# A change to a kernel

A Trainium2 kernel in Tile for eight cores. Each change is traced through the code before it is run; then its result is given, and at the end why.

## The inputs

From the reference program:

~~~python
kernel_name = 'mk_macaron_d1_jaxref_r8_a635c9'
~~~

The reference program's inputs, by name, type and shape, before any split over the cores:

~~~text
L0_attn_x: bfloat16 [4, 512, 128]
L0_attn_W_qkv: bfloat16 [128, 384]
L0_attn_b_qkv: bfloat16 [384]
L0_attn_W_proj: bfloat16 [128, 128]
L0_attn_b_proj: bfloat16 [128]
L0_ffn_Wqkv: bfloat16 [6, 128, 3072]
L0_ffn_q_scale: bfloat16 [6, 64]
L0_ffn_k_scale: bfloat16 [6, 64]
L0_ffn_Wo: bfloat16 [6, 1024, 128]
L0_ffn_ln_g: bfloat16 [6, 128]
L0_ffn_ln_b: bfloat16 [6, 128]
L0_ffn_W1: bfloat16 [6, 128, 682]
L0_ffn_b1: bfloat16 [6, 682]
L0_ffn_W2: bfloat16 [6, 341, 128]
L0_ffn_b2: bfloat16 [6, 128]
~~~

## The kernel

This version passes the check below. Parts that the changes do not touch are left out, as marked.

~~~python
import math
from contextlib import ExitStack
import ml_dtypes
import numpy as np
import concourse.bass as bass
from concourse import mybir
from concourse.libnrt import PhysicalAddress
from concourse.kernels.custom_comms.subchip_allgather import plan
F32 = mybir.dt.float32
BF16 = mybir.dt.bfloat16
ACT = mybir.ActivationFunctionType
ALU = mybir.AluOpType
DEPTH = 6
NEG = -1e30
T = 256
# ... lines 16 to 21 stand in the diff
    return np.ascontiguousarray(a).astype(ml_dtypes.bfloat16)
def _consts():
    p = np.arange(128)
    c = {}
    c["ident"] = np.eye(128)
    c["cmat"] = np.eye(128) - 1.0 / 128
    c["jmat"] = np.full((128, 128), 1.0 / 128)
# ... lines 29 to 37 left out
        for row, sel in ((8, isb), (10, isb), (12, 1 - isb), (14, isb)):
# ... lines 39 to 65 left out
        par.append(np.concatenate([m, ko.reshape(128, 1024)], axis=1))
    return c, np.concatenate(par, axis=0)
def _rot():
# ... lines 69 to 72 left out
    bs = (half + 0.4 * 64) / (1.4 * 64)
    sc = bs[None, :].astype(np.float64) ** ((t - 256) / 16)[:, None]
    tabs = np.stack([np.cos(fr) * sc, np.sin(fr) * sc, np.cos(fr) / sc, np.sin(fr) / sc])
    tabs = tabs.transpose(2, 0, 1).reshape(32, 4, 2, 2, 128)
# ... lines 77 to 83 stand in the diff
        self.refs = {}
    def op(self, eng, dur, fn, reads=(), writes=(), alloc=(), tab=None, mode="f", after=(), low=0.0):
        k = len(self.ops)
        deps = {}
        for nm in reads:
            d = self.last[nm]
            for q in d:
                deps[q] = max(deps.get(q, 0.0), self.lat(self.ops[q]["eng"], eng))
        for nm, lat in after:
            for q in self.last.get(nm, ()):
                deps[q] = max(deps.get(q, 0.0), lat)
        banks = set()
        for nm in list(reads) + list(writes):
            if nm in self.refs:
                banks.add(nm)
        for nm, tag in alloc:
            self.refs[nm] = dict(tag=tag, n=0, bank=None)
# ... lines 101 to 107 stand in the diff
            if nm not in writes:
                self.last[nm] = [k]
        return k
    def join(self, name, parts):
# ... lines 112 to 116 left out
    def run(self, banks, warm):
        ops = self.ops
# ... lines 119 to 123 left out
        prio = [0.0] * n
        for k in range(n - 1, -1, -1):
            prio[k] = ops[k]["dur"] + max((l + prio[q] for q, l in succ[k]), default=0.0) - ops[k]["low"]
        free_at = {t: [(0.0, b) for b in bl] for t, bl in banks.items()}
        eng_free = dict(PE=0.0, ACT=0.0, DVE=0.0, PL=0.0)
        mode, tab = "f", "L"
# ... lines 130 to 134 left out
        while rdy:
            best = None
            cand = []
            for k, t in rdy.items():
# ... lines 139 to 141 left out
                if o["alloc"]:
# ... lines 143 to 145 left out
                    for tag, c in need.items():
                        if len(free_at[tag]) < c:
                            ok = False
                            break
                        st = max(st, sorted(z[0] for z in free_at[tag])[c - 1])
                if not ok:
# ... lines 152 to 162 stand in the diff
            if e == "PE":
# ... lines 164 to 181 stand in the diff
                ft, b = lst.pop(0)
                free_at[tag] = lst
                self.refs[nm]["bank"] = b
            fin = st + o["dur"]
# ... lines 186 to 192 stand in the diff
                if left[nm] == 0:
                    r = self.refs[nm]
                    free_at[r["tag"]].append((rel[nm], r["bank"]))
            for q, l in succ[k]:
                o2 = ops[q]
                o2["t"] = max(o2.get("t", 0.0), fin + l)
# ... lines 199 to 205 left out
def kernel(tc, ins, outs):
    nc = tc.nc
    with ExitStack() as es:
        cp = es.enter_context(tc.sbuf_pool(name="const", bufs=1))
        wk = es.enter_context(tc.sbuf_pool(name="work", bufs=2))
        ps = es.enter_context(tc.psum_pool(name="psum", bufs=1))
        _build(tc, nc, ins, outs, cp, wk, ps)
def _build(tc, nc, ins, outs, cp, wk, ps):
# ... lines 214 to 220 stand in the diff
        PE.matmul(out, lhsT, rhs, start=start, stop=stop, skip_group_check=True)
    def pe(cols):
        return cols * 0.00051 + 0.003
    def act(cols, psum=True):
        return (cols + (61 if psum else 112)) / 1200.0
    def dve(cols, acc=1):
        return 0.066 + cols / 960.0 / acc
# ... lines 228 to 234 left out
    call = np.concatenate([cst[k] for k in order], axis=1)
# ... lines 236 to 238 left out
    csb = cp.tile([128, early], BF16, name="csb")
# ... lines 240 to 245 left out
    for st in range(2):
        nc.sync.dma_start(out=xtm[:, st, :], in_=x_in[bass.ds(nc.s_assert_within(pid >> 1, 0, 3, skip_runtime_bounds_check_because="pid is below 8"), 1), st, bass.ds(pid & 1, 1)].rearrange("b q p c -> (b q p) c"))
    nc.scalar.dma_start(out=csb[:], in_=cdram[:, 0:early])
    rk, rv, rx, rm = {}, {}, {}, {}
    for st in range(2):
# ... lines 251 to 263 left out
        off, n = offs[k]
        return csb[:, off:off + n] if off < early else csb2[:, off - early:off - early + n]
    ident, cmat, jmat, jblk = C("ident"), C("cmat"), C("jmat"), C("jblk")
# ... lines 267 to 269 left out
    one = cp.tile([128, 1], BF16, name="one")
# ... lines 271 to 279 left out
    vt = []
# ... lines 281 to 284 left out
    wraw, wv, wo, w2, w1r = [], [], [], [], []
    def load(l):
        t = wk.tile([128, 2048], BF16, name="wraw", tag="wraw", bufs=2)
        nc.sync.dma_start(out=t[:], in_=ins["L0_ffn_Wqkv"][l][:, 0:2048])
        wraw.append(t)
        t = cp.tile([128, 1024], BF16, name=f"wv{l}")
        nc.sync.dma_start(out=t[:], in_=ins["L0_ffn_Wqkv"][l][:, 2048:3072])
        wv.append(t)
# ... lines 293 to 299 stand in the diff
        nc.sync.dma_start(out=t[:, 0:2, :], in_=ins["L0_ffn_W2"][l][0:256, :].rearrange("(c p) n -> p c n", p=128))
        nc.sync.dma_start(out=t[0:85, 2, :], in_=ins["L0_ffn_W2"][l][256:341, :])
        w2.append(t)
# ... lines 303 to 317 left out
    tabs, b1t, w1g, wqk = {}, {}, {}, {}
    MC = [(0, 128), (128, 128), (256, 85)]
# ... lines 320 to 324 left out
    vec = cp.tile([128, 3, 6], F32, name="vec")
# ... lines 326 to 331 left out
    sps = banks["o"][1][:, 0:24].rearrange("p (a l) -> p a l", a=4)
    for i in range(4):
        mm(sps[:, i, :], srep[0:6, i].rearrange("l r f -> l (r f)"), ident[0:6, 0:6])
    svec = cp.tile([128, 4, 6], F32, name="svec")
    V.tensor_copy(svec[:], sps)
    snv = cp.tile([128, 4, 6], F32, name="snv")
# ... lines 338 to 344 stand in the diff
        for s in range(2):
# ... lines 346 to 357 stand in the diff
        def f1():
            bp = S(nm)
            for i in range(6):
                off, n = MC[i % 3]
                off += 341 * (i // 3)
                mm(bp[0:n, i:i + 1], w1r[l][:, off:off + n], lnb[:, l:l + 1], True, False)
                mm(bp[0:n, i:i + 1], b1all[0:6, off:off + n], ident[0:6, l:l + 1], False, True)
        def f2():
            bp = S(nm)
# ... lines 367 to 377 stand in the diff
                for s in range(2):
# ... lines 379 to 388 stand in the diff
    def send_next(cc, sem, st, dsts, src):
        for arm in tc.SwitchCoreId([POOL], n=128):
            me = plan(2, 0)[arm.pa.phys]
            if neighbours(me, st)[0]:
                w = me.writes[1 - me.rank]
                pa = PhysicalAddress.from_phys(w.dst)
                dst = dsts[st if me.rank == 0 else 1]
                cc.remote_dma(dst, src, remote_sem=cc.sems[sem + (0 if me.rank == 0 and st == 0 else 1)], pid=pa.pnc, routing_id=pa.rid, dma_engine_mask=w.engines)
    def recv_all(cc, items):
        for arm in tc.SwitchCoreId([POOL], n=128):
            me = plan(2, 0)[arm.pa.phys]
            for sem, dsts in items:
# ... lines 401 to 403 left out
    def swap_pair(cc, sem, dst, src):
        for arm in tc.SwitchCoreId([POOL], n=128):
# ... lines 406 to 408 left out
            cc.remote_dma(dst, src, remote_sem=cc.sems[sem], pid=pa.pnc, routing_id=pa.rid, dma_engine_mask=w.engines)
            cc.wait_inc(cc.sems[sem], 8, acquire=[dst])
    NS = 14
    def semof(call, l, i):
# ... lines 413 to 415 left out
    def msg(cc, call, l, i, st, dsts, src, reads, key):
        S.op("PL", 0.35, lambda: send_next(cc, semof(call, l, i), st, dsts, src()), reads=reads, writes=[f"{key}.{st}"])
    def halo(key, st):
        return [(f"{key}.0", HALO)] if st == 1 else []
    xt = {}
    def newx():
        return wk.tile([128, B], F32, name="x", tag="x", bufs=8)
    def shifted(k, st, xname, h, hkey):
        box = {}
        def f0():
            box["xs"] = wk.tile([128, B], BF16, name="xs", tag="xs", bufs=4)
            V.tensor_copy(box["xs"][0:64, :], xt[xname][0:64, :])
        S.op("DVE", 0.135, f0, reads=[xname], writes=[k + "xs0"])
        S.op("ACT", act(127, False), lambda: A.copy(box["xs"][64:128, 1:B], xt[xname][64:128, 0:B - 1]), reads=[xname, k + "xs0"], writes=[k + "xs1"])
        S.op("DVE", 0.069, lambda: V.tensor_copy(box["xs"][64:128, 0:1], h[64:128, :]), reads=[k + "xs0"], writes=[k + "xs2"], after=halo(hkey, st))
        S.join(k + "xs", [k + "xs0", k + "xs1", k + "xs2"])
# ... lines 432 to 443 stand in the diff
        S.op("ACT", act(n), f2, reads=[k + "v"], writes=[k + "lv"], tab="L")
        def f3():
            box["rs"] = wk.tile([128, n], F32, name="lnrs", tag=f"lnrs{n}")
            A.activation(box["rs"][:], box["lv"][:], ACT.Exp, scale=-0.5)
        S.op("ACT", act(n, False), f3, reads=[k + "lv"], writes=[k + "rs"], tab="L")
        return box
    def attn_layer(cc, call, l, st, xin):
        k = f"a{call}.{l}.{st}."
        kh = f"h{call}.{l}."
# ... lines 453 to 462 stand in the diff
                    V.tensor_copy(d, sr)
            S.op("ACT" if hf else "DVE", act(512) if hf else dve(512), f, reads=[k + f"V{hf}"], writes=[k + f"v{hf}"])
# ... lines 465 to 501 stand in the diff
                    V.tensor_tensor(W[g, "qk"][:, s], W[g, 0][:, s], W[g, 1][:, 1 - s], ALU.add)
            S.op("DVE", 2 * dve(256, 2), f, reads=[kg + "m0", kg + "m1"], writes=[kg + "qk"])
            def f(g=g):
                W[g, "khs"] = wk.tile([128, 2, 32], BF16, name=f"khs{g}", bufs=2)
                G.tensor_copy(W[g, "khs"][:], W[g, "qk"][:, :, 1, B - 32:B])
            S.op("PL", 0.18, f, reads=[kg + "qk"], writes=[kg + "khs"])
# ... lines 508 to 515 left out
            def f(g=g, kg=kg):
                qk = W[g, "qk"]
                for r in range(4):
                    mm(S(kg + f"S{r}")[:, 0:160], ident, msk[st], True, False)
                for s in range(2):
                    for hb in range(2):
                        for r in range(4):
                            pr = slice(32 * r, 32 * r + 32)
                            if hb == 0:
                                mm(S(kg + f"S{r}")[:, 0:128], qk[pr, s, 1, :], qk[pr, s, 0, :], False, s == 1)
# ... lines 526 to 538 stand in the diff
                vh = rv[l, st][:].rearrange("p (h d) -> p h d", h=16)
                for r in range(4):
                    mm(ot[:, r, :], pt[:, r, 0:128], vt[st][:, 4 * g + r, :], r == 0, False)
                for r in range(4):
                    mm(ot[0:32, r, :], pt[:, r, 128:160], vh[:, 4 * g + r, :], False, True)
            S.op("PE", 8 * pe(65) + 0.11, f, reads=[kg + f"pt{r}" for r in range(4)] + [k + "v"], writes=[kg + "O"], alloc=[(kg + "O", "o")], mode="c",
                 after=halo(kh + "v", st))
            def f(g=g, kg=kg):
                W[g, "rd"] = wk.tile([128, 4, 1], F32, name="rd", tag="rd", bufs=4)
                V.reciprocal(W[g, "rd"][:], S(kg + "O")[:, 0:260].rearrange("p (r d) -> p r d", r=4)[:, :, 64:65])
# ... lines 549 to 562 stand in the diff
            S.op("DVE", dve(256, 2), f, reads=[kg + "T"], writes=[kg + "oT"])
# ... lines 564 to 570 stand in the diff
            V.tensor_tensor(xt[xm][:], S(k + "y")[:, 0:B], xt[xin][:], ALU.add)
        S.op("DVE", dve(B), f, reads=[k + "y", xin], writes=[xm])
        msg(cc, call, l, 5, st, [rm[l, 0][64:128, :], rm[l, 1][64:128, :]], lambda: xt[xm][64:128, B - 1:B], [xm], kh + "m")
        return xm
    def ffn_layer(cc, call, l, st, xin):
        k = f"f{call}.{l}.{st}."
        bx = shifted(k, st, xin, rm[l, st], f"h{call}.{l}.m")
        bl = ln(k, [k + "xs"], lambda: bx["xs"][:])
# ... lines 579 to 592 stand in the diff
            for i in range(3):
                n = MC[i][1]
                A.activation(W["gl"][0:n, i, :], S(k + "G")[0:n, B * i:B * i + B], ACT.Gelu, bias=b1t[l][0:n, 3 + i:4 + i])
        S.op("ACT", 3 * act(B), f, reads=[k + "G", f"b1t{l}"], writes=[k + "gl"], tab="G")
        def f():
            for i in range(3):
                n = MC[i][1]
                V.scalar_tensor_tensor(W["u"][0:n, i, :], S(k + "A")[0:n, B * i:B * i + B], b1t[l][0:n, i:i + 1], W["gl"][0:n, i, :], ALU.add, ALU.mult)
        S.op("DVE", 3 * dve(B), f, reads=[k + "A", k + "gl"], writes=[k + "u"])
        def f():
# ... lines 603 to 609 stand in the diff
            V.scalar_tensor_tensor(xt[xo][:], S(k + "z")[:, 0:B], vec[:, 2, l:l + 1], xt[xin][:], ALU.add, ALU.add)
        S.op("DVE", dve(B), f, reads=[k + "z", xin], writes=[xo])
        return xo
    X = [cp.tile([128, B], F32, name=f"X{st}") for st in range(2)]
    def macaron_ffn(cc, call, Xn):
        items = []
        for l in range(DEPTH):
            for i, bufs in [(6, rx), (4, rv), (5, rm)]:
                sl = slice(0, 32) if i == 4 else slice(64, 128)
                items.append((semof(call, l, i), [bufs[l, 0][sl, :], bufs[l, 1][sl, :]]))
            for g in range(4):
                items.append((semof(call, l, g), [rk[l, 0, g][:, 0:64], rk[l, 1, g][:, 0:64]]))
        S.op("PL", 2.0, lambda: recv_all(cc, items), reads=Xn, writes=[f"recv{call}"])
        cur = []
        for st in range(2):
            k = f"n{call}.{st}."
            box = {}
            def f(st=st, box=box):
                box["xb"] = wk.tile([128, B], BF16, name="xb", tag="xb")
                V.tensor_copy(box["xb"][:], X[st][:])
            S.op("DVE", 0.135, f, reads=[Xn[st]], writes=[k + "xb"])
            bl = ln(k, [k + "xb"], lambda box=box: box["xb"][:])
            def f(k=k, bl=bl):
                xt[k + "x"] = newx()
                V.tensor_tensor(xt[k + "x"][:], S(k + "y")[:, 0:B], bl["rs"][:], ALU.mult)
            S.op("DVE", dve(B), f, reads=[k + "y", k + "rs"], writes=[k + "x"])
            cur.append(k + "x")
        for l in range(DEPTH):
            for st in range(2):
                msg(cc, call, l, 6, st, [rx[l, 0][64:128, :], rx[l, 1][64:128, :]], lambda nm=cur[st]: xt[nm][64:128, B - 1:B], [cur[st], f"recv{call}"], f"h{call}.{l}.x")
            if call == 0:
                def f(l=l):
                    if l + 1 < DEPTH:
                        load(l + 1)
                    else:
                        nc.sync.dma_start(out=wag[:], in_=ins["L0_attn_W_qkv"][:, :])
                        nc.sync.dma_start(out=wpj[:], in_=ins["L0_attn_W_proj"][:, :])
                        nc.sync.dma_start(out=bag[:], in_=ins["L0_attn_b_qkv"][:].rearrange("(o n) -> o n", o=1))
                        nc.sync.dma_start(out=bpj[:], in_=ins["L0_attn_b_proj"][:].rearrange("(o n) -> o n", o=1))
                        nc.sync.dma_start(out=csb2[:], in_=cdram[:, early:late])
                S.op("PL", 0.0, f, reads=[cur[0]], writes=[f"load{l + 1}"])
                if l + 1 < DEPTH:
                    S.last[f"wready{l + 1}"] = S.last[f"load{l + 1}"]
            mids = [attn_layer(cc, call, l, st, cur[st]) for st in range(2)]
            if call == 0 and l + 1 < DEPTH:
                S.pending = l + 1
# ... lines 656 to 662 stand in the diff
            nm = f"X{call}.{st}"
            S.op("DVE", dve(B), lambda st=st, c=cur[st]: V.scalar_tensor_tensor(X[st][:], xt[c][:], 0.5, X[st][:], ALU.mult, ALU.add), reads=[cur[st], Xn[st]], writes=[nm])
            out.append(nm)
        return out
    def prep_after(l):
        n0 = len(S.ops)
# ... lines 669 to 673 left out
    def global_attn(cc, Xn):
        dt_, ko_, wp_, br_, kg_, qg_ = {}, {}, {}, {}, {}, {}
        def f():
            dt_["t"] = wk.tile([128, 16, 128], BF16, name="dtab", tag="wraw")
            nc.sync.dma_start(out=dt_["t"][:], in_=cdram[:, late:o].rearrange("p (h c) -> p h c", h=16))
            ko_["t"] = wk.tile([128, 4, 256], BF16, name="kaugo", bufs=1)
            nc.sync.dma_start(out=ko_["t"][:], in_=pdram[bass.ds((pid & 1) * 128, 128), 160:1184].rearrange("p (g c) -> p g c", g=4))
            wp_["t"] = wk.tile([128, 2, 16, 32], BF16, name="wpad", bufs=1)
            G.memset(wp_["t"][:], 0.0)
            G.tensor_copy(wp_["t"][:, :, :, 0:8], wag[:, 0:256].rearrange("k (z h d) -> k z h d", z=2, h=16))
            br_["t"] = wk.tile([1, 2, 16, 32], BF16, name="brow", bufs=1)
            G.memset(br_["t"][:], 0.0)
            G.tensor_copy(br_["t"][:, :, :, 0:8], bag[:, 0:256].rearrange("k (z h d) -> k z h d", z=2, h=16))
        S.op("PL", 4.0, f, reads=[f"a0.{DEPTH - 1}.0.1.khs", f"load{DEPTH}"], writes=["gset"])
        gb = cp.tile([128, 9], F32, name="gb")
        def f():
            bp = S("gbp")
            for z in range(2):
# ... lines 692 to 698 stand in the diff
            k = f"g{st}."
            box = {}
            def f(st=st, box=box):
                box["xb"] = wk.tile([128, B], BF16, name="xb", tag="xb")
                V.tensor_copy(box["xb"][:], X[st][:])
            S.op("DVE", 0.135, f, reads=[Xn[st]], writes=[k + "xb"])
            bl = ln(k, [k + "xb"], lambda box=box: box["xb"][:])
            S.op("DVE", dve(B), lambda st=st, k=k, bl=bl: V.tensor_tensor(xnk[:, B * st:B * st + B], S(k + "y")[:, 0:B], bl["rs"][:], ALU.mult), reads=[k + "y", k + "rs"], writes=[k + "xn"])
        S.join("xnk", ["g0.xn", "g1.xn"])
        S.op("PL", 0.4, lambda: swap_pair(cc, nsem - 2, xno[:], xnk[:]), reads=["xnk"], writes=["xsw"])
# ... lines 709 to 711 left out
        vg = cp.tile([128, 4, 16, 9], BF16, name="vg")
        G.memset(vg[:, :, :, 8:9], 1.0)
        def f():
            kg_["t"] = wk.tile([128, 4, 2, T], BF16, name="kg", tag="wraw")
            qg_["t"] = wk.tile([128, 4, T], BF16, name="qg", bufs=1)
        def proj(z, g, w):
# ... lines 718 to 720 left out
            def f1():
                if not kg_:
                    f()
                dst = qg_["t"][:, g, :] if z == 0 else kg_["t"][:, g, w, :]
                aug = qaug if z == 0 else (kaug[:, g, :] if w == 0 else ko_["t"][:, g, :])
                V.scalar_tensor_tensor(dst, S(nm)[:, 0:T], gb[:, 4 * z + g:4 * z + g + 1], aug, ALU.add, ALU.add)
            S.op("DVE", dve(T), f1, reads=[nm, "gb"], writes=[nm + "s"])
        def vblk(kb):
            nm = f"gv{kb}"
            def f1():
                mm(S(nm)[:, 0:128], xns[kb // 2][:, 128 * (kb % 2):128 * (kb % 2) + 128], wag[:, 256:384], True, False)
                mm(S(nm)[:, 0:128], onerow[:], bag[0:1, 256:384], False, True)
            S.op("PE", 2 * pe(128), f1, reads=[xr[kb // 2], "gset"], writes=[nm], alloc=[(nm, "p")])
            S.op("DVE", dve(128), lambda: V.tensor_copy(vg[:, kb, :, 0:8], S(nm)[:, 0:128].rearrange("p (h d) -> p h d", h=16)), reads=[nm], writes=[nm + "s"])
        first = [True]
        pvn = []
        for w in range(2):
            for g in range(4):
                if w == 0:
                    proj(0, g, 0)
                proj(1, g, w)
# ... lines 742 to 774 stand in the diff
            bx = {}
            def f1(st=st, bx=bx):
                ov = S("og")[:, 144 * st:144 * st + 144].rearrange("p (h d) -> p h d", h=16)
                bx["om"] = wk.tile([128, 128], BF16, name="ogm", tag="ogm")
                rd = wk.tile([128, 16, 1], F32, name="rdg", tag="rdg")
                V.reciprocal(rd[:], ov[:, :, 8:9])
                V.tensor_tensor(bx["om"][:].rearrange("p (h d) -> p h d", h=16), ov[:, :, 0:8], rd[:].to_broadcast([128, 16, 8]), ALU.mult)
            S.op("DVE", 0.55, f1, reads=["og"], writes=[k + "m"])
            S.op("PE", pe(128), lambda k=k, bx=bx: PE.transpose(S(k + "t")[:, 0:64].bitcast(BF16), bx["om"][:], ident), reads=[k + "m"], writes=[k + "t"], alloc=[(k + "t", "p")])
            def f1(k=k, bx=bx):
                bx["oT"] = wk.tile([128, 128], BF16, name="ogT", tag="ogT")
                V.tensor_copy(bx["oT"][:], S(k + "t")[:, 0:64].bitcast(BF16))
            S.op("DVE", 0.14, f1, reads=[k + "t"], writes=[k + "T"])
            S.op("PE", pe(128), lambda k=k, bx=bx: mm(S(k + "y")[:, 0:128], wpj[:], bx["oT"][:]), reads=[k + "T"], writes=[k + "y"], alloc=[(k + "y", "p")])
            S.op("DVE", dve(128), lambda k=k, st=st: V.scalar_tensor_tensor(X[st][:], S(k + "y")[:, 0:128], gb[:, 8:9], X[st][:], ALU.add, ALU.add), reads=[k + "y", Xn[st]], writes=[f"Xg{st}"])
# ... lines 790 to 792 left out
    nsem = (2 if TWO_SETS else 1) * NS * DEPTH + 2
    E = mybir.EngineType
    with tc.collective(replica_groups=[list(range(8))], shared_outs=shared, sems=nsem) as cc, \
            tc.manual_schedule(engines={E.Activation, E.PE, E.DVE}):
        mine = cp.tile([128, 256], BF16, name="mine")
# ... lines 798 to 804 stand in the diff
        Xn = macaron_ffn(cc, 0, ["Xi0", "Xi1"])
        Xn = global_attn(cc, Xn)
        Xn = macaron_ffn(cc, 1, Xn)
        for st in range(2):
            bx = {}
            def f(st=st, bx=bx):
# ... lines 811 to 817 stand in the diff
        cc.wait_inc(cc.sems[nsem - 1], 16, acquire=[every[:]])
    for b in range(4):
        for st in range(2):
            eng = (nc.sync, nc.scalar)[st]
            eng.dma_start(out=outs[0][b, 256 * st:256 * st + 256].rearrange("(q p) c -> p q c", q=2),
                          in_=every[:, 2 * b:2 * b + 2, 128 * st:128 * st + 128])
~~~

## The check

Each version is built for the chip and then run in the instruction-level simulator with its race detector on. The run must end, and the outputs must be finite and agree with the reference within bounds. A version can fail by a data race, a semaphore race, a deadlock, NaN or inf, wrong values, a read of memory that it has not written, or a refusal by the build. The simulator fills memory that was never written with NaN and refuses most reads of bytes that still belong to an earlier tile. Tile gives a tile its slot at its first write; tiles of one tag take their slots in the order in which the code first writes them, while other ready work may be reordered; a deadlock over slots is found when the kernel is built.

## Change 1, to the kernel above

~~~diff
--- before.py
+++ after.py
@@ -16,6 +16,7 @@
 LNEXP = "natural_log_exp_and_others"
 GELU = "gelu_and_others"
 TWO_SETS = False
+VP, FP = "p", "p"
 def input_shard_spec():
     return {}
 def _bf(a):
@@ -77,7 +78,9 @@
     tabs = np.tile(tabs, (4, 1, 1, 1, 1)).transpose(3, 0, 1, 2, 4)
     return np.ascontiguousarray(tabs.reshape(256, 4 * T)).astype(np.float32)
 class Sched:
-    CAP = {"p": 2, "s": 4, "o": 2}
+    dry = False
+    TWAIT = 0.8
+    WIN = 0.06
     LAT = {("PE", "PE"): 0.0, ("DVE", "DVE"): 0.13, ("ACT", "ACT"): 0.15, ("PL", "PL"): 0.05}
     def __init__(self):
         self.ops, self.last = [], {}
@@ -101,7 +104,7 @@
             banks.add(nm)
         for nm in banks:
             self.refs[nm]["n"] += 1
-        self.ops.append(dict(eng=eng, dur=dur, fn=fn, deps=deps, alloc=list(alloc), banks=banks, tab=tab, mode=mode, low=low))
+        self.ops.append(dict(eng=eng, dur=dur, fn=fn, deps=deps, alloc=list(alloc), banks=banks, tab=tab, mode=mode, low=low, nm=(list(writes) + [a[0] for a in alloc] + [""])[0]))
         for nm in writes:
             self.last[nm] = [k]
         for nm, tag in alloc:
@@ -152,11 +155,11 @@
                     continue
                 eff = st
                 if o["tab"] and o["tab"] != tab:
-                    eff += 1.28 if st - t < 0.8 else 0.0
+                    eff = max(t, eng_free["ACT"] + 1.28) if st - t < self.TWAIT else st
                 cand.append((eff, k, st))
             assert cand, "scheduler is stuck"
             m = min(c[0] for c in cand)
-            best = max((c for c in cand if c[0] <= m + 0.06), key=lambda c: prio[c[1]])
+            best = max((c for c in cand if c[0] <= m + self.WIN), key=lambda c: prio[c[1]])
             _, k, st = best
             o = ops[k]
             e = o["eng"]
@@ -164,18 +167,19 @@
                 gap = st - eng_free["PE"]
                 if gap > 0.33:
                     pick = None
-                    for tag, lst in free_at.items():
-                        for (ft, b) in lst:
+                    for tag in ("o", "p"):
+                        for (ft, b) in free_at[tag]:
                             if ft <= eng_free["PE"] + 0.01:
                                 pick = b
-                    if pick is not None:
+                    if pick is not None and not self.dry:
                         warm(pick, min(8, int((gap - 0.05) / 0.27)))
                 if o["mode"] != mode:
                     st += 0.11
                     mode = o["mode"]
             if o["tab"] and o["tab"] != tab:
                 tab = o["tab"]
-                self.load(tab)
+                if not self.dry:
+                    self.load(tab)
                 st = max(st, eng_free["ACT"] + 1.28)
             for nm, tag in o["alloc"]:
                 lst = sorted(free_at[tag], key=lambda z: z[0])
@@ -186,7 +190,9 @@
             eng_free[e] = fin
             del rdy[k]
             order.append(k)
-            o["fn"]()
+            if not self.dry:
+                o["fn"]()
+            o["st"], o["fin"] = st, fin
             for nm in o["banks"]:
                 left[nm] -= 1
                 rel[nm] = max(rel[nm], fin + 0.12)
@@ -214,7 +220,14 @@
     V, A, G, PE = nc.vector, nc.scalar, nc.gpsimd, nc.tensor
     POOL = mybir.EngineType.Pool
     B = 128
-    banks = {t: [ps.tile([128, 512], F32, name=f"{t}{i}") for i in range(c)] for t, c in Sched.CAP.items()}
+    banks = {t: [ps.tile([128, 512], F32, name=f"{t}{i}")[:] for i in range(2)] for t in "po"}
+    sbank = [ps.tile([128, 512], F32, name=f"s{i}") for i in range(4)]
+    for r in range(4):
+        banks[f"s{r}"] = [sbank[r][:, 0:160], sbank[r][:, 160:320]]
+    bufs = dict(sq=4, lns=3, rn=4, xh=4, aa=3, bb=3, pt=4, om=4, pg=8)
+    for nm, c in bufs.items():
+        banks["b." + nm] = [None] * c
+    banks["t"] = [sbank[r][:, 320:512] for r in range(4)]
     S = Sched()
     S.load = lambda tab: A.preload_act_table_set(LNEXP if tab == "L" else GELU)
     def mm(out, lhsT, rhs, start=True, stop=True):
@@ -293,7 +306,7 @@
         t = cp.tile([128, 8, 128], BF16, name=f"wo{l}")
         nc.sync.dma_start(out=t[:], in_=ins["L0_ffn_Wo"][l].rearrange("(c p) n -> p c n", p=128))
         wo.append(t)
-        t = wk.tile([128, 682], BF16, name="w1r")
+        t = cp.tile([128, 682], BF16, name=f"w1r{l}")
         nc.sync.dma_start(out=t[:], in_=ins["L0_ffn_W1"][l])
         w1r.append(t)
         t = cp.tile([128, 3, 128], BF16, name=f"w2{l}")
@@ -338,7 +351,7 @@
     V.tensor_scalar(snv[:], sps, -1.0, None, ALU.mult)
     def warm(bank, n):
         for _ in range(n):
-            mm(bank[:], ident, csb[:, 0:512])
+            mm(bank, ident, csb[:, 0:512])
     def prep(l):
         wp_ = cp.tile([128, 2, 4, 2, 4, 32], BF16, name=f"wqk{l}")
         wqk[l] = wp_
@@ -346,12 +359,9 @@
             def f(s=s):
                 src = wraw[l][:].rearrange("k (m r s f) -> k m r s f", r=4, s=2, f=32)
                 dst = wp_[:].rearrange("k z g s r f -> k (z g) s r f")
-                V.tensor_copy(dst[:, :, s], src[:, :, :, s, :])
-            S.op("DVE", dve(1024, 2), f, writes=[f"wqk{l}.{s}"], low=40 * (l > 0))
+                (V if l == 0 else G).tensor_copy(dst[:, :, s], src[:, :, :, s, :])
+            S.op("PL" if l else "DVE", 1.1 if l else dve(1024, 2), f, writes=[f"wqk{l}.{s}"], low=40 * (l > 0))
         S.join(f"wqk{l}", [f"wqk{l}.0", f"wqk{l}.1"])
-        wg = cp.tile([128, 682], BF16, name=f"w1g{l}")
-        w1g[l] = wg
-        S.op("DVE", dve(682, 2), lambda: V.tensor_scalar(wg[:], w1r[l][:], vec[:, 0, l:l + 1], None, ALU.mult), writes=[f"w1g{l}"], low=40 * (l > 0))
         bt = cp.tile([128, 6], F32, name=f"b1t{l}")
         b1t[l] = bt
         nm = f"b1p{l}"
@@ -367,11 +377,12 @@
             for i in (0, 3):
                 V.tensor_copy(bt[:, i:i + 2], bp[:, i:i + 2])
                 V.tensor_copy(bt[0:85, i + 2:i + 3], bp[0:85, i + 2:i + 3])
-        S.op("PE", 0.9, f1, writes=[nm], alloc=[(nm, "o")], low=40 * (l > 0))
+        S.op("PE", 0.9, f1, writes=[nm], alloc=[(nm, "t")], low=40 * (l > 0))
         S.op("DVE", 0.28, f2, reads=[nm], writes=[f"b1t{l}"], low=40 * (l > 0))
     def mktabs(call, l, after):
         tb = wk.tile([128, 2, 2, 2, 2, B], BF16, name="tab")
         tabs[call, l] = tb
+        first = (call, l) == (0, 0)
         names = []
         for z in range(2):
             for kind in range(2):
@@ -379,10 +390,10 @@
                     def f(z=z, kind=kind, s=s):
                         src = rot[:, 2 * z + kind, :].rearrange("p (a t) -> p a t", a=2)
                         sc = (svec if kind == 0 or s == 0 else snv)[:, 2 * z + s, l:l + 1]
-                        V.tensor_scalar(tb[:, kind, :, s, z, :], src, sc, None, ALU.mult)
+                        (V if first else G).tensor_scalar(tb[:, kind, :, s, z, :], src, sc, None, ALU.mult)
                     nm = f"tab{call}.{l}.{z}{kind}{s}"
                     names.append(nm)
-                    S.op("DVE", 0.263, f, writes=[nm], after=[(a, 0.1) for a in after], low=40 * (l > 0 or call > 0))
+                    S.op("DVE" if first else "PL", 0.263 if first else 0.5, f, writes=[nm], after=[(a, 0.1) for a in after], low=40 * (l > 0 or call > 0))
         S.join(f"tab{call}.{l}", names)
     def neighbours(me, st):
         return (st == 0 or me.rank == 0), (st == 1 or me.rank == 1)
@@ -432,12 +443,12 @@
         return box
     def ln(k, rd, get, n=B):
         box = {}
-        S.op("PE", pe(n), lambda: mm(S(k + "y")[:, 0:n], cmat, get()), reads=rd, writes=[k + "y"], alloc=[(k + "y", "p")])
+        S.op("PE", pe(n), lambda: mm(S(k + "y")[:, 0:n], cmat, get()), reads=rd, writes=[k + "y"], alloc=[(k + "y", "t")])
         def f1():
             box["sq"] = wk.tile([128, n], BF16, name="lnsq", tag=f"lnsq{n}")
             A.activation(box["sq"][:], S(k + "y")[:, 0:n], ACT.Square)
         S.op("ACT", act(n), f1, reads=[k + "y"], writes=[k + "sq"])
-        S.op("PE", pe(n), lambda: mm(S(k + "v")[:, 0:n], jmat, box["sq"][:]), reads=[k + "sq"], writes=[k + "v"], alloc=[(k + "v", "o")])
+        S.op("PE", pe(n), lambda: mm(S(k + "v")[:, 0:n], jmat, box["sq"][:]), reads=[k + "sq"], writes=[k + "v"], alloc=[(k + "v", "t")])
         def f2():
             box["lv"] = wk.tile([128, n], F32, name="lnlv", tag=f"lnlv{n}")
             A.activation(box["lv"][:], S(k + "v")[:, 0:n], ACT.Ln, bias=epsb[:])
@@ -453,10 +464,10 @@
         bx = shifted(k, st, xin, rx[l, st], kh + "x")
         W = {}
         def vproj(hf):
-            S.op("PE", pe(512), lambda: mm(S(k + f"V{hf}")[:], bx["xs"][:], wv[l][:, 512 * hf:512 * hf + 512]),
-                 reads=[k + "xs"], writes=[k + f"V{hf}"], alloc=[(k + f"V{hf}", "s")])
+            S.op("PE", pe(512), lambda: mm(S(k + f"V{hf}"), bx["xs"][:], wv[l][:, 512 * hf:512 * hf + 512]),
+                 reads=[k + "xs"], writes=[k + f"V{hf}"], alloc=[(k + f"V{hf}", VP)])
             def f():
-                d, sr = vt[st][:, 8 * hf:8 * hf + 8, 0:64], S(k + f"V{hf}")[:].rearrange("p (h d) -> p h d", h=8)
+                d, sr = vt[st][:, 8 * hf:8 * hf + 8, 0:64], S(k + f"V{hf}").rearrange("p (h d) -> p h d", h=8)
                 if hf:
                     A.copy(d, sr)
                 else:
@@ -465,37 +476,37 @@
         for g in range(4):
             kg = k + f"{g}."
             def f(g=g, kg=kg):
-                t = S(kg + "P")[:].rearrange("p (s z t) -> p s z t", z=2, s=2)
+                t = S(kg + "P").rearrange("p (s z t) -> p s z t", z=2, s=2)
                 for z in range(2):
                     for s in range(2):
                         mm(t[:, s, z, :], wqk[l][:, z, g, s].rearrange("k r f -> k (r f)"), bx["xs"][:])
             S.op("PE", 4 * pe(B), f, reads=[k + "xs", f"wqk{l}"], writes=[kg + "P"], alloc=[(kg + "P", "p")])
             def f(g=g, kg=kg):
-                W[g, "sq"] = wk.tile([128, 2, 2, B], BF16, name="sq", tag="sq", bufs=4)
-                A.activation(W[g, "sq"][:].rearrange("p s z t -> p (s z t)"), S(kg + "P")[:], ACT.Square)
-            S.op("ACT", act(512), f, reads=[kg + "P"], writes=[kg + "sq"])
+                W[g, "sq"] = wk.tile([128, 2, 2, B], BF16, name="sq", tag="sq", bufs=bufs["sq"])
+                A.activation(W[g, "sq"][:].rearrange("p s z t -> p (s z t)"), S(kg + "P"), ACT.Square)
+            S.op("ACT", act(512), f, reads=[kg + "P"], writes=[kg + "sq"], alloc=[(kg + "sq", "b.sq")])
             def f(g=g, kg=kg):
                 for s in range(2):
                     mm(S(kg + "J")[:, 0:256], jblk, W[g, "sq"][:, s].rearrange("p z t -> p (z t)"), s == 0, s == 1)
             S.op("PE", 2 * pe(256), f, reads=[kg + "sq"], writes=[kg + "J"], alloc=[(kg + "J", "o")])
             def f(g=g, kg=kg):
-                W[g, "ln"] = wk.tile([128, 256], F32, name="lns", tag="lns", bufs=3)
+                W[g, "ln"] = wk.tile([128, 256], F32, name="lns", tag="lns", bufs=bufs["lns"])
                 A.activation(W[g, "ln"][:], S(kg + "J")[:, 0:256], ACT.Ln, scale=float(2.0 ** 24), bias=tinyb[:])
-            S.op("ACT", act(256), f, reads=[kg + "J"], writes=[kg + "ln"], tab="L")
-            def f(g=g, kg=kg):
-                W[g, "rn"] = wk.tile([128, 1, 2 * B], BF16, name="rn", tag="rn", bufs=3)
+            S.op("ACT", act(256), f, reads=[kg + "J"], writes=[kg + "ln"], tab="L", alloc=[(kg + "ln", "b.lns")])
+            def f(g=g, kg=kg):
+                W[g, "rn"] = wk.tile([128, 1, 2 * B], BF16, name="rn", tag="rn", bufs=bufs["rn"])
                 A.activation(W[g, "rn"][:, 0, :], W[g, "ln"][:], ACT.Exp, scale=-0.5, bias=l2b[:])
-            S.op("ACT", act(256, False), f, reads=[kg + "ln"], writes=[kg + "rn"], tab="L")
-            def f(g=g, kg=kg):
-                W[g, "xh"] = wk.tile([128, 2, 2, B], BF16, name="xh", tag="xh", bufs=3)
-                t = S(kg + "P")[:].rearrange("p (s c) -> p s c", s=2)
+            S.op("ACT", act(256, False), f, reads=[kg + "ln"], writes=[kg + "rn"], tab="L", alloc=[(kg + "rn", "b.rn")])
+            def f(g=g, kg=kg):
+                W[g, "xh"] = wk.tile([128, 2, 2, B], BF16, name="xh", tag="xh", bufs=bufs["xh"])
+                t = S(kg + "P").rearrange("p (s c) -> p s c", s=2)
                 V.scalar_tensor_tensor(W[g, "xh"][:].rearrange("p s z t -> p s (z t)"), W[g, "rn"][:].to_broadcast([128, 2, 2 * B]), 1e12, t, ALU.min, ALU.mult)
-            S.op("DVE", dve(512), f, reads=[kg + "P", kg + "rn"], writes=[kg + "xh"])
+            S.op("DVE", dve(512), f, reads=[kg + "P", kg + "rn"], writes=[kg + "xh"], alloc=[(kg + "xh", "b.xh")])
             for kind in range(2):
                 def f(g=g, kind=kind):
-                    W[g, kind] = wk.tile([128, 2, 2, B], BF16, name="ab"[kind] * 2, tag="ab"[kind] * 2, bufs=3)
+                    W[g, kind] = wk.tile([128, 2, 2, B], BF16, name="ab"[kind] * 2, tag="ab"[kind] * 2, bufs=bufs["aa"])
                     V.tensor_tensor(W[g, kind][:], W[g, "xh"][:], tabs[call, l][:, kind, st], ALU.mult)
-                S.op("DVE", dve(512, 2), f, reads=[kg + "xh", f"tab{call}.{l}"], writes=[kg + f"m{kind}"])
+                S.op("DVE", dve(512, 2), f, reads=[kg + "xh", f"tab{call}.{l}"], writes=[kg + f"m{kind}"], alloc=[(kg + f"m{kind}", "b." + "ab"[kind] * 2)])
             def f(g=g):
                 W[g, "qk"] = wk.tile([128, 2, 2, B], BF16, name=f"qk{st}{g}", bufs=1)
                 for s in range(2):
@@ -526,13 +537,13 @@
                             else:
                                 mm(S(kg + f"S{r}")[:, 128:160], rk[l, st, g][pr, 32 * s:32 * s + 128], qk[pr, s, 0, 0:32], False, s == 1)
             S.op("PE", 4 * pe(160) + 2 * pe(160) + 0.11, f, reads=[kg + "qk"], writes=[kg + f"S{r}" for r in range(4)],
-                 alloc=[(kg + f"S{r}", "s") for r in range(4)], mode="r", after=halo(kh + f"k{g}", st))
+                 alloc=[(kg + f"S{r}", f"s{r}") for r in range(4)], mode="r", after=halo(kh + f"k{g}", st))
             for r in range(4):
                 def f(g=g, r=r, kg=kg):
                     if r == 0:
-                        W[g, "pt"] = wk.tile([128, 4, 160], BF16, name="pt", tag="pt", bufs=3)
+                        W[g, "pt"] = wk.tile([128, 4, 160], BF16, name="pt", tag="pt", bufs=bufs["pt"])
                     A.activation(W[g, "pt"][:, r, :], S(kg + f"S{r}")[:, 0:160], ACT.Exp, scale=8.0)
-                S.op("ACT", act(160), f, reads=[kg + f"S{r}"] + ([kg + "pt0"] if r else []), writes=[kg + f"pt{r}"], tab="L")
+                S.op("ACT", act(160), f, reads=[kg + f"S{r}"] + ([kg + "pt0"] if r else []), writes=[kg + f"pt{r}"], tab="L", alloc=[] if r else [(kg + "pt0", "b.pt")])
             def f(g=g, kg=kg):
                 ot = S(kg + "O")[:, 0:260].rearrange("p (r d) -> p r d", r=4)
                 pt = W[g, "pt"]
@@ -549,14 +560,14 @@
             S.op("DVE", 0.09, f, reads=[kg + "O"], writes=[kg + "rd"])
             def f(g=g, kg=kg):
                 ot = S(kg + "O")[:, 0:260].rearrange("p (r d) -> p r d", r=4)
-                W[g, "om"] = wk.tile([128, 4, 64], BF16, name="om", tag="om", bufs=4)
+                W[g, "om"] = wk.tile([128, 4, 64], BF16, name="om", tag="om", bufs=bufs["om"])
                 V.tensor_tensor(W[g, "om"][:], ot[:, :, 0:64], W[g, "rd"][:].to_broadcast([128, 4, 64]), ALU.mult)
-            S.op("DVE", dve(256), f, reads=[kg + "O", kg + "rd"], writes=[kg + "om"])
+            S.op("DVE", dve(256), f, reads=[kg + "O", kg + "rd"], writes=[kg + "om"], alloc=[(kg + "om", "b.om")])
             def f(g=g, kg=kg):
                 t = S(kg + "T")[:, 0:128].bitcast(BF16).rearrange("p (i t) -> p i t", i=2)
                 for i in range(2):
                     PE.transpose(t[:, i, :], W[g, "om"][:, 2 * i:2 * i + 2, :].rearrange("p r d -> p (r d)"), ident)
-            S.op("PE", 2 * pe(B), f, reads=[kg + "om"], writes=[kg + "T"], alloc=[(kg + "T", "o")])
+            S.op("PE", 2 * pe(B), f, reads=[kg + "om"], writes=[kg + "T"], alloc=[(kg + "T", "t")])
             def f(g=g, kg=kg):
                 W[g, "oT"] = wk.tile([128, 2, B], BF16, name="oT", tag="oT", bufs=8)
                 V.tensor_copy(W[g, "oT"][:], S(kg + "T")[:, 0:128].bitcast(BF16).rearrange("p (i t) -> p i t", i=2))
@@ -564,7 +575,7 @@
         def f():
             for i in range(8):
                 mm(S(k + "y")[:, 0:B], wo[l][:, i, :], W[i // 2, "oT"][:, i % 2, :], i == 0, i == 7)
-        S.op("PE", 8 * pe(B), f, reads=[k + f"{g}.oT" for g in range(4)], writes=[k + "y"], alloc=[(k + "y", "o")])
+        S.op("PE", 8 * pe(B), f, reads=[k + f"{g}.oT" for g in range(4)], writes=[k + "y"], alloc=[(k + "y", "t")])
         xm = k + "xm"
         def f():
             xt[xm] = newx()
@@ -579,14 +590,14 @@
         W = {}
         def f():
             W["xn"] = wk.tile([128, B], BF16, name="xn", tag="xn", bufs=3)
-            V.tensor_tensor(W["xn"][:], S(k + "y")[:, 0:B], bl["rs"][:], ALU.mult)
+            V.scalar_tensor_tensor(W["xn"][:], S(k + "y")[:, 0:B], vec[:, 0, l:l + 1], bl["rs"][:], ALU.mult, ALU.mult)
         S.op("DVE", dve(B), f, reads=[k + "y", k + "rs"], writes=[k + "xn"])
         for nm, o0 in (("G", 341), ("A", 0)):
             def f(nm=nm, o0=o0):
                 for i in range(3):
                     off, n = MC[i]
-                    mm(S(k + nm)[0:n, B * i:B * i + B], w1g[l][:, o0 + off:o0 + off + n], W["xn"][:])
-            S.op("PE", 3 * pe(B), f, reads=[k + "xn", f"w1g{l}"], writes=[k + nm], alloc=[(k + nm, "s")])
+                    mm(S(k + nm)[0:n, B * i:B * i + B], w1r[l][:, o0 + off:o0 + off + n], W["xn"][:])
+            S.op("PE", 3 * pe(B), f, reads=[k + "xn"], writes=[k + nm], alloc=[(k + nm, FP)])
         def f():
             W["gl"] = wk.tile([128, 3, B], BF16, name="gl", tag="gl")
             W["u"] = wk.tile([128, 3, B], BF16, name="u", tag="u")
@@ -603,7 +614,7 @@
             for i in range(3):
                 n = MC[i][1]
                 mm(S(k + "z")[:, 0:B], w2[l][0:n, i, :], W["u"][0:n, i, :], i == 0, i == 2)
-        S.op("PE", 3 * pe(B), f, reads=[k + "u"], writes=[k + "z"], alloc=[(k + "z", "o")])
+        S.op("PE", 3 * pe(B), f, reads=[k + "u"], writes=[k + "z"], alloc=[(k + "z", "t")])
         xo = k + "xo"
         def f():
             xt[xo] = newx()
@@ -656,7 +667,7 @@
                 prep_after(l + 1)
             if call == 0 or l + 1 < DEPTH:
                 nl = (call, l + 1) if l + 1 < DEPTH else (1, 0)
-                mktabs(*nl, after=[f"a{call}.{l}.0.0.m0"])
+                mktabs(*nl, after=[f"a{call}.{l}.0.0.m0"] + ([f"a{call}.{l - 1}.1.{g}.m{i}" for g in range(4) for i in range(2)] if l else [f"a0.{DEPTH - 1}.1.{g}.m{i}" for g in range(4) for i in range(2)] if call else []))
             cur = [ffn_layer(cc, call, l, st, mids[st]) for st in range(2)]
         out = []
         for st in range(2):
@@ -692,7 +703,7 @@
                 for g in range(4):
                     mm(bp[:, 4 * z + g:4 * z + g + 1], br_["t"][0:1, z, 4 * g:4 * g + 4, :].rearrange("k h d -> k (h d)"), one[0:1, :])
             mm(bp[:, 8:9], bpj[0:1, :], one[0:1, :])
-        S.op("PE", 0.5, f, reads=["gset"], writes=["gbp"], alloc=[("gbp", "o")])
+        S.op("PE", 0.5, f, reads=["gset"], writes=["gbp"], alloc=[("gbp", "t")])
         S.op("DVE", 0.08, lambda: V.tensor_copy(gb[:], S("gbp")[:, 0:9]), reads=["gbp"], writes=["gb"])
         xnk = cp.tile([128, T], BF16, name="xnk")
         for st in range(2):
@@ -742,33 +753,33 @@
                 if g == 0:
                     vblk(2 * w)
                     vblk(2 * w + 1)
-                nms = [f"gs{w}{g}{r}" for r in range(4)]
-                def f1(w=w, g=g, nms=nms):
-                    for kb in range(2):
-                        for r in range(4):
-                            pr = slice(32 * r, 32 * r + 32)
-                            mm(S(nms[r])[:, T * kb:T * kb + T], kg_["t"][pr, g, w, 128 * kb:128 * kb + 128], qg_["t"][pr, g, :], kb == 0, True)
-                    if w == 0:
-                        for r in range(4):
-                            for kb in range(2):
-                                c0 = T * kb + 128 * kb
-                                mm(S(nms[r])[:, c0:c0 + 128], ident, dt_["t"][:, 4 * g + r, :], False, True)
-                S.op("PE", 2 * pe(T) + (8 * pe(128) if w == 0 else 0) + 0.11, f1, reads=[f"gp0{g}0s", f"gp1{g}{w}s"], writes=nms, alloc=[(nm, "s") for nm in nms], mode="r")
-                for r in range(4):
-                    pb = {}
-                    def f1(nm=nms[r], pb=pb):
-                        pb["t"] = wk.tile([128, 2, T], BF16, name="pg", tag="sq", bufs=4)
-                        A.activation(pb["t"][:].rearrange("p a t -> p (a t)"), S(nm)[:], ACT.Exp, scale=1.0 / math.sqrt(8.0))
-                    S.op("ACT", act(512), f1, reads=[nms[r]], writes=[nms[r] + "p"], tab="L")
-                    def f2(w=w, g=g, r=r, pb=pb):
-                        h = 4 * g + r
-                        for kb in range(2):
-                            for qb in range(2):
-                                mm(S("og")[:, 144 * qb + 9 * h:144 * qb + 9 * h + 9], pb["t"][:, kb, 128 * qb:128 * qb + 128], vg[:, 2 * w + kb, h, :], first[0], w == 1 and kb == 1)
-                                first[0] = False
-                    al = [("og", "o")] if not pvn else []
-                    S.op("PE", 4 * 0.06, f2, reads=[nms[r] + "p", f"gv{2 * w}s", f"gv{2 * w + 1}s"] + ([] if al else ["og"]), writes=["og"], alloc=al)
-                    pvn.append(1)
+                for kb in range(2):
+                    for rp in range(2):
+                        hs = (2 * rp, 2 * rp + 1)
+                        nm = f"gs{w}{g}{kb}{rp}"
+                        def f1(w=w, g=g, kb=kb, hs=hs):
+                            for r in hs:
+                                pr = slice(32 * r, 32 * r + 32)
+                                mm(sbank[r][:, 0:T], kg_["t"][pr, g, w, 128 * kb:128 * kb + 128], qg_["t"][pr, g, :], True, w == 1)
+                            if w == 0:
+                                for r in hs:
+                                    mm(sbank[r][:, 128 * kb:128 * kb + 128], ident, dt_["t"][:, 4 * g + r, :], False, True)
+                        S.op("PE", pe(T) + (2 * pe(128) if w == 0 else 0) + 0.11, f1, reads=[f"gp0{g}0s", f"gp1{g}{w}s"], writes=[nm],
+                             alloc=[(nm + f"{r}{c}", f"s{r}") for r in hs for c in "ab"], mode="r")
+                        for r in hs:
+                            pb = {}
+                            def f1(r=r, pb=pb):
+                                pb["t"] = wk.tile([128, T], BF16, name="pg", tag="pg", bufs=bufs["pg"])
+                                A.activation(pb["t"][:], sbank[r][:, 0:T], ACT.Exp, scale=1.0 / math.sqrt(8.0))
+                            S.op("ACT", act(256), f1, reads=[nm, nm + f"{r}a", nm + f"{r}b"], writes=[nm + f"{r}p"], tab="L", alloc=[(nm + f"{r}p", "b.pg")])
+                            def f2(w=w, g=g, r=r, kb=kb, pb=pb):
+                                h = 4 * g + r
+                                for qb in range(2):
+                                    mm(S("og")[:, 144 * qb + 9 * h:144 * qb + 9 * h + 9], pb["t"][:, 128 * qb:128 * qb + 128], vg[:, 2 * w + kb, h, :], first[0], w == 1 and kb == 1)
+                                    first[0] = False
+                            al = [("og", "o")] if not pvn else []
+                            S.op("PE", 2 * 0.06, f2, reads=[nm + f"{r}p", f"gv{2 * w}s", f"gv{2 * w + 1}s"] + ([] if al else ["og"]), writes=["og"], alloc=al)
+                            pvn.append(1)
         res = []
         for st in range(2):
             k = f"go{st}"
@@ -798,7 +809,7 @@
         for st in range(2):
             def f(st=st):
                 PE.transpose(S(f"xt{st}")[:, 0:64].bitcast(BF16), xtm[:, st, :], ident)
-            S.op("PE", 0.1, f, writes=[f"xt{st}"], alloc=[(f"xt{st}", "o")])
+            S.op("PE", 0.1, f, writes=[f"xt{st}"], alloc=[(f"xt{st}", "t")])
             S.op("DVE", 0.2, lambda st=st: V.tensor_copy(X[st][:], S(f"xt{st}")[:, 0:64].bitcast(BF16)), reads=[f"xt{st}"], writes=[f"Xi{st}"])
         prep(0)
         mktabs(0, 0, ())
@@ -811,7 +822,7 @@
                 bx["xb"] = wk.tile([128, B], BF16, name="xb", tag="xb")
                 V.tensor_copy(bx["xb"][:], X[st][:])
             S.op("DVE", 0.135, f, reads=[Xn[st]], writes=[f"fx{st}"])
-            S.op("PE", 0.1, lambda st=st, bx=bx: PE.transpose(S(f"ft{st}")[:, 0:64].bitcast(BF16), bx["xb"][:], ident), reads=[f"fx{st}"], writes=[f"ft{st}"], alloc=[(f"ft{st}", "o")])
+            S.op("PE", 0.1, lambda st=st, bx=bx: PE.transpose(S(f"ft{st}")[:, 0:64].bitcast(BF16), bx["xb"][:], ident), reads=[f"fx{st}"], writes=[f"ft{st}"], alloc=[(f"ft{st}", "t")])
             S.op("DVE", 0.2, lambda st=st: V.tensor_copy(mine[:, 128 * st:128 * st + 128], S(f"ft{st}")[:, 0:64].bitcast(BF16)), reads=[f"ft{st}"], writes=[f"mine{st}"])
         S.run(banks, warm)
         cc.remote_dma_broadcast_einops(every[:], mine[:], remote_sem=cc.sems[nsem - 1], repeat="R p f -> S p R f")
~~~

### Trace

1. Hunks in order.
 - New names `VP, FP = "p", "p"`. `CAP` becomes the class fields `dry`, `TWAIT` and `WIN`. `op` records `nm`. The table-switch estimate, `warm` tags and `dry` guards change in `run`.
 - PSUM: "p" and "o" keep two banks each. Four `sbank` tiles are cut into two slots of 160 columns (tags s0..s3) and one of 192 (tag "t").
 - SBUF tokens "b.sq", "b.lns" and so on appear, with `[None] * c`.
 - `w1r` moves to the const pool, one per layer; `w1g` goes, and its scale moves into `xn`.
 - `wqk` copies for l>0 and tables after the first move to GpSimd. `mktabs` gets more `after` names.
 - LN, transposes, Wo, W2 and small outputs use "t"; V, G and A use "p".
 - Global scores are done per key block and head pair in `sbank[r][:, 0:T]`, with `pg` in its own tag, 8 buffers.

2. PSUM sizes. 2 + 2 + 4 tiles of 2 KiB fill the 8 banks, as before. In `sbank[r]` the slots are 0:160, 160:320 and 320:512. S needs 160 columns. In "t", LN, Wo and z need 128, T needs 128 fp32 columns, `b1p` 6 and `gbp` 9; all are below 192. G and A need 384 and V 512, in a whole "p" bank. No overrun.

3. Does a `start=True` in one slot spoil a sum in another slot of the bank? The Trainium skill's PSUM page says that it clears written-bits over the whole bank on the written quadrants, but not data. So the danger is a group still open when another starts. S opens with `mm(S(kg + f"S{r}")[:, 0:160], ident, msk[st], True, False)` and finishes inside the same `f`. Wo's eight matmuls, z's three and each pair of `b1p` also run within one op. `f` is emitted whole and PE is in `manual_schedule`, so nothing starts in between. The sums that span ops (`og`) sit in "o", a whole bank. Finished data survive a clear.

4. Can ACT read one half while PE writes the other or DVE reads "t"? That would be a collision on bank and quadrant. All are slices of one tile `sbank[r]`, and Tile orders same-bank accesses by two engines within a tensor. Row tiles: head r uses row group r and bank r, both in attention and in `sbank[r][:, 0:T]`; two row groups never share a bank.

5. Global scores, w=0, g=0, kb=1, rp=1: hs=(2,3), and allocs are a and b of s2 and s3. Columns 0:256 lie in the two slots 0:320. K=32 matmuls write with start, then `dt_` adds in 128:256 without start; the old code used columns T·kb+128·kb, hence the same query block. `exp` reads `nm`, `nm{r}a` and `nm{r}b`, so both slots stay counted until it ends. `pb` is fresh per head and `f2` binds it by default. PV takes 128qb of the tile and `vg[:, 2w+kb, h]`, matching the old indices. Chained reads of "og" keep the first start first. Values hold.

6. Do the tokens match the tiles? `sq` is allocated at its ACT write and counted down by J's read; `rn` by xh; `xh` by m0 and m1; aa/bb by qk; `pt0` by the O op, with pt1..3 reading `pt0`; `om` by T. Python buffers use the same `bufs` numbers. The loop variable `bufs` in `macaron_ffn` is local to that function and hides nothing in `attn_layer`.

7. Can `assert cand` fail, a wait in a ring? Follow the holds: P waits on sq, J, ln, rn, xh; these wait on aa/bb, freed by qk. Could three groups hold only aa and three others only bb? That needs six live xh, and there are four. O waits on om, om on T, T on "t". LN's y keeps a "t" slot while v wants another, but each of two strips has at most one y, so of four slots two remain for v and short users.

8. FFN: could both "p" banks hold A while both G wait? G and A of a strip become ready together, need one "p" each, and G is first in the code with the longer tail (G, gl, u against A, u). So G precedes its A, and gl frees G without A. No ring.

9. Tags without tokens: `lnsq128`, `lnlv128`, `lnrs128`, gl and u have two buffers (pool default). Each strip's next LN follows its previous xn through the residual, so at most two are live. `rd` is bounded by the two "o" banks holding O. `oT` has 8 for 2 strips of 4 groups. No write waits on a reader emitted later on its own engine.

10. Tables: tag "tab" has two slots. (0,2) reuses (0,0): made at l=1, after `a0.1.0.0.m0`, which follows all strip-0 work of layer 0, and after all m0/m1 of `a0.0.1`. At call 0, l=5, (1,0) reuses (0,4): names a0.4.1. At call 1, l=0, (1,1) reuses (0,5): names a0.5.1. All readers precede the write. GpSimd reads `rot`, `svec` and `snv`, all SBUF; no PSUM operand moves there. `prep`'s copy reads `wraw`, also SBUF. Where `prep_after` ties these ops to `load{l}`, the lines are left out.

11. Weights: `w1r[l]` is written by `load` and stays to call 1, since it is a const tile per layer. Attention of l needs `wqk{l}`, so `load(l)` is emitted before the FFN indexes `w1r[l]`. Scale: old, (w·γ)ᵀ(y·rs); new, wᵀ(y·γ·rs), with γ in `vec[:, 0, l:l+1]` per contracted partition. Only rounding differs. `scalar_tensor_tensor` has one PSUM tensor (`y`) and one SBUF tensor (`rs`): legal.

12. Space per partition: w1r +8184−2728, w1g −8184, rn +512, xh +1024, pt +1280, pg +4096: about +4.1 KiB. The total cannot be formed from the printed lines.

13. Slot APs: `banks` now holds APs, and `warm` uses `mm(bank, ...)`; `banks["o"][1][:, 0:24]` slices an AP, fine. `warm` searches only "o" and "p", whole banks that are free, so it cannot overwrite "t" or S data.

14. Forecast: no fault is met. The riskiest access is the "t" slot beside open S slots in one bank; each group ending within its own op closes it, together with Tile's ordering within `sbank[r]`. What remains is SBUF space and the unseen lines of `prep_after`. A pass is expected.

Verdict before the run: it passes the check (chance of passing: 75 in 100).

### Result

The version failed with a data race.

~~~text
concourse.bass_interp.WorkerRaceCondition: Worker process crashed during simulation: 1 (exit code 1), 7 (exit code 1)
Worker 1 raised bass_rust.PsumBankConflict: PSUM bank conflict (core 0): PE WRITE(s3_110) and the earlier PE WRITE(s3_110) both use PSUM bank 7, partitions 0-31, and nothing orders them: the earlier instruction is PE instruction #1750 and engine PE is only synchronized with PE instructions through #1662. PSUM collision: two Tensor Engine matmuls from different row tiles (stationary operands at SBUF partitions 96 and 0, tiling mode 32x128) write the same PSUM bank quadrant (partitions 0-127 and 0-127) without ordering. The PE array runs different row tiles of one tiling mode concurrently; on tr [cut]
Prior Instruction I-13309 :  PE Matmult out=[dt.float32@s3_110_set+288:[[512, 128], [1, 32]]] in=[dt.bfloat16@qk03_13124_set+49408:[[512, 32], [1, 32]], dt.bfloat16@rk2_0_3_155_set+15392:[[160, 32], [1, 128]]] start_tensor_calc=False stop_tensor_calc=True tile_size=(32, 128) tile_position=(96, 0) ldweights=False  update:S[PE_88]+=3 layer=timed_kernel
Current Instruction I-13453 :  PE Matmult out=[dt.float32@s3_110_set+320:[[512, 128], [1, 1]]] in=[dt.bfloat16@csb_111_set+3:[[672, 6], [1, 1]], dt.bfloat16@b1all_312_set:[[682, 6], [1, 128]]] start_tensor_calc=False stop_tensor_calc=True tile_size=(32, 128) tile_position=(0, 0) ldweights=False  layer=timed_kernel
Prior Instruction Traceback:
File "kernel.py", line 218, in kernel
_build(tc, nc, ins, outs, cp, wk, ps)
File "kernel.py", line 827, in _build
S.run(banks, warm)
File "kernel.py", line 194, in run
o["fn"]()
File "kernel.py", line 538, in f
mm(S(kg + f"S{r}")[:, 128:160], rk[l, st, g][pr, 32 * s:32 * s + 128], qk[pr, s, 0, 0:32], Fals
~~~

## Trying a fix

Two PE writes meet in `s3`, PSUM bank 7. The earlier, I-13309, is head 3's `rk[l, st, g]` matmul at column 288: stationary rows from partition 96, tile (96, 0). The later, I-13453, is `b1all[0:6, ...]` against `ident[0:6, ...]` at column 320: K=6, tile (0, 0), same 32x128 mode. PE is synchronized only through #1662, the earlier write is #1750, and queue order does not separate row tiles. Moving `b1p` from "o" to "t" set it off: "t" lies beside S. `gbp` has the same slip, with K=1 operands `br_["t"][0:1, ...]` and `bpj[0:1, :]`. Both need banks without row tiles 32, 64 or 96. "o" has none: J, O and `og` contract 128 partitions. It served both before; other "t" users contract 128 or 85. The message is cut after "on tr".

~~~diff
--- before.py
+++ after.py
@@ -378,5 +378,5 @@
                 V.tensor_copy(bt[:, i:i + 2], bp[:, i:i + 2])
                 V.tensor_copy(bt[0:85, i + 2:i + 3], bp[0:85, i + 2:i + 3])
-        S.op("PE", 0.9, f1, writes=[nm], alloc=[(nm, "t")], low=40 * (l > 0))
+        S.op("PE", 0.9, f1, writes=[nm], alloc=[(nm, "o")], low=40 * (l > 0))
         S.op("DVE", 0.28, f2, reads=[nm], writes=[f"b1t{l}"], low=40 * (l > 0))
     def mktabs(call, l, after):
@@ -704,5 +704,5 @@
                     mm(bp[:, 4 * z + g:4 * z + g + 1], br_["t"][0:1, z, 4 * g:4 * g + 4, :].rearrange("k h d -> k (h d)"), one[0:1, :])
             mm(bp[:, 8:9], bpj[0:1, :], one[0:1, :])
-        S.op("PE", 0.5, f, reads=["gset"], writes=["gbp"], alloc=[("gbp", "t")])
+        S.op("PE", 0.5, f, reads=["gset"], writes=["gbp"], alloc=[("gbp", "o")])
         S.op("DVE", 0.08, lambda: V.tensor_copy(gb[:], S("gbp")[:, 0:9]), reads=["gbp"], writes=["gb"])
         xnk = cp.tile([128, T], BF16, name="xnk")
~~~

After the patch the `s` banks receive 32-row matmuls only from their own head's row group; `b1p` and `gbp` write "o", where no other row group writes. Each holds one of two "o" banks until one DVE copy that allocates nothing, so no ring forms with J, O or `og`. Memory totals do not change. The remaining risk is a later fault that this early stop hid, in the global scores, GpSimd's new work or a left-out line. Chance of passing: 84 in 100.

The patched version passed the check.

The check confirms the patch as a whole; it was not run on a chip. It cures the fault: both short contractions leave the score banks. The `gbp` hunk was not tested alone. The forecast's "until one DVE copy" is false for `b1p`: its `f2` makes four `V.tensor_copy` calls in one scheduled op. Given up is the "t" slot for these two outputs, which again compete with J, O and `og` for "o". The printed code shows no other place to mend; that the left-out lines put no conflicting row tile into "o" or "t" rests on the passing run alone.

## Why change 1 failed

The deciding rule is in the message and on the Trainium skill's PSUM page: different row tiles may not access one bank at the same time, and software must order them. Before the change, `b1p` and `gbp` lay in "o", where no score row tile writes.

A real collision on the chip shows as error 1004 or as silently wrong sums. Whether this pair overlaps in time is unclear: a 128-row matmul, `w1r` with `lnb`, is issued just before the flagged one.

The trace in hindsight. The trace's forecast was wrong. Step 4 claimed: "Row tiles: head r uses row group r and bank r ... two row groups never share a bank." It looked only at the score matmuls. The contraction depth of the new tenants of `sbank` was not checked.

The diff shows the new tag of `b1p`, and the printed `f1` shows its six-row operands. "t" is carved from all four `sbank` tiles, so row tile 0 meets row tile 32, 64 or 96 in three of them.

The step's other support, Tile's same-bank ordering, covers two engines; two PE writes get queue order only, which is not enough across row tiles.

Before the change, scores held a whole "s" bank, whose next tenant was placed after the `Exp` reader's release; likely that dependence protected reuse by another row tile.

Step 14 rested on step 4. The byte counts of step 12 hold. The patched version passed with the rest of the change in place.

To carry over. When a change lets PSUM outputs share a bank, list the contraction rows and start partition of every matmul that may write there; a short contraction (here 6 rows or 1, both in row tile 0) occupies only one row tile of the array. It needs a bank quadrant apart from other row tiles of the same tiling mode, or a dependence, a wait or an explicit drain that makes one write finish before the other starts.
